# A change to a kernel

A Trainium2 kernel in raw Bass. Each change is traced through the code before it is run; then its result is given, and at the end why.

## The inputs

From the reference program:

~~~python
kernel_name = 'mk_xattn_ffn_d4_seqx_r8_367e93'
~~~

The reference program's inputs, by name, type and shape:

~~~text
x: float32 [4, 512, 128]
ctx_1024: float32 [4, 77, 128]
mask_BxS2_bf1: bool [4, 77]
mask_Bx1xSxS2_fk1: float32 [4, 1, 512, 77]
mask_BxS2_bk0: bool [4, 77]
L0_xattn_Wq: float32 [128, 128]
L0_xattn_bq: float32 [128]
L0_xattn_Wk: float32 [128, 128]
L0_xattn_bk: float32 [128]
L0_xattn_Wv: float32 [128, 128]
L0_xattn_bv: float32 [128]
L0_xattn_Wo: float32 [128, 128]
L0_xattn_bo: float32 [128]
L0_ffn_Wg: float32 [128, 8]
L0_ffn_gamma: float32 [8, 128]
L0_ffn_beta: float32 [8, 128]
L0_ffn_W1: float32 [8, 128, 512]
L0_ffn_b1: float32 [8, 512]
L0_ffn_W2: float32 [8, 512, 128]
L0_ffn_b2: float32 [8, 128]
L1_xattn_ln_x_g: float32 [128]
L1_xattn_ln_x_b: float32 [128]
L1_xattn_ln_l_g: float32 [128]
L1_xattn_ln_l_b: float32 [128]
L1_xattn_qn_g: float32 [64]
L1_xattn_kn_g: float32 [64]
L1_xattn_Wq: float32 [128, 1024]
L1_xattn_Wkv: float32 [128, 2048]
L1_xattn_Wout: float32 [1024, 128]
L1_xattn_bout: float32 [128]
L1_ffn_router_w: float32 [8, 128]
L1_ffn_actor_w1: float32 [50, 128]
L1_ffn_actor_b1: float32 [50]
L1_ffn_actor_w2: float32 [6, 50]
L1_ffn_actor_b2: float32 [6]
L1_ffn_gate_w: float32 [8, 336, 128]
L1_ffn_up_w: float32 [8, 336, 128]
L1_ffn_down_w: float32 [8, 128, 336]
L2_xattn_wq: float32 [128, 128]
L2_xattn_bq: float32 [128]
L2_xattn_wk: float32 [128, 128]
L2_xattn_bk: float32 [128]
L2_xattn_wv: float32 [128, 128]
L2_xattn_bv: float32 [128]
L2_xattn_wo: float32 [128, 128]
L2_xattn_bo: float32 [128]
L2_ffn_P_w: float32 [64, 128]
L2_ffn_U1: float32 [12, 64]
L2_ffn_U2: float32 [12, 64]
L2_ffn_U3: float32 [12, 64]
L2_ffn_W1: float32 [12, 512, 128]
L2_ffn_W2: float32 [12, 128, 512]
L2_ffn_b2: float32 [12, 128]
L3_xattn_ln_gamma: float32 [128]
L3_xattn_ln_beta: float32 [128]
L3_xattn_Wq: float32 [128, 512]
L3_xattn_Wkv: float32 [128, 1024]
L3_xattn_Wout: float32 [512, 128]
L3_ffn_router_w: float32 [128, 8]
L3_ffn_router_b: float32 [8]
L3_ffn_sw1: float32 [128, 256]
L3_ffn_sb1: float32 [256]
L3_ffn_sw2: float32 [256, 128]
L3_ffn_sb2: float32 [128]
L3_ffn_rw1: float32 [8, 128, 256]
L3_ffn_rb1: float32 [8, 256]
L3_ffn_rw2: float32 [8, 256, 128]
L3_ffn_rb2: float32 [8, 128]
~~~

## The kernel

This version passes the check below. Parts that the changes do not touch are left out, as marked.

~~~python
from contextlib import ExitStack
import concourse.bass as bass
from concourse import mybir
F32 = mybir.dt.float32
F32R = mybir.dt.float32r
U8 = mybir.dt.uint8
U32 = mybir.dt.uint32
ALU = mybir.AluOpType
ACT = mybir.ActivationFunctionType
AX = mybir.AxisListType
P = 128
BATCH, SEQ, KEYS = 4, 512, 77
TILES = BATCH * SEQ // P
TPB = SEQ // P
HALVES = 2
NORM_EPS = 1e-5
VECS = {}
# ... lines 18 to 21 left out
ROWS = ["L0_bv", "L0_bo", "L1_bout", "L2_bv", "L2_bo", "L3f_rb", "L1f_b2"]
class Core:
    def __init__(self, nc, ctx, dram, layers):
        self.nc, self.ctx, self.dram, self.layers = nc, ctx, dram, layers
# ... lines 26 to 30 left out
        self.rows = self.sb(ctx, "rows", [P, len(ROWS), P])
# ... lines 32 to 34 left out
        self.one = self.sb(ctx, "one", [P, 1])
        self.count12 = self.sb(ctx, "count12", [P, 12])
    def sb(self, ctx, name, shape, dt=F32):
        return ctx.enter_context(self.nc.sbuf_tensor(f"sb_{name}", shape, dt))
    def sem(self, name):
        return self.nc.alloc_semaphore(name)
# ... lines 41 to 43 left out
    def pair(self, name):
        return [self.sem(f"{name}{u}") for u in range(HALVES)]
    def vec(self, name, i=0):
        at = VECS[name][0] + i
        return self.vecs[:, at:at + 1]
    def row(self, name):
        return self.rows[:, ROWS.index(name), :]
def split_product(pe, out, stationary, moving, start=True, stop=True):
    (sh, sl), (mh, ml) = stationary, moving
    pe.matmul(out, sl, mh, start=start, stop=False)
    pe.matmul(out, sh, ml, start=False, stop=False)
    return pe.matmul(out, sh, mh, start=False, stop=stop)
class InOrder:
    def __init__(self, eng, sem):
        self.eng, self.sem, self.n = eng, sem, 0
    def __call__(self, ins, base=0):
        self.n += 1
        ins.then_inc(self.sem, 1)
        self.eng.wait_ge(self.sem, base + self.n)
def bcast(ap, dims):
# ... lines 64 to 67 left out
    return ap.broadcast_to(shape)
def constants(c):
    nc, d = c.nc, c.dram
    loaded, built = c.sem("loaded"), c.sem("built")
    counts = c.ctx.enter_context(nc.sbuf_tensor("counts", [P, 12], mybir.dt.int32))
    with nc.Block() as block:
        @block.sync
        def _(sp):
            sp.dma_start(c.resid[:], d["x"]).then_inc(loaded, 16)
            sp.dma_start(c.vecs[:], d["vecs"]).then_inc(loaded, 16)
            sp.dma_start(c.rows[:], d["rows"]).then_inc(loaded, 16)
# ... lines 79 to 81 left out
        def _(pool):
# ... lines 83 to 85 left out
            pool.memset(c.one[:], 1.0)
# ... lines 87 to 97 left out
class Norm:
    def __init__(self, c, ctx, tag, inner_eps=None, gain=None, shift=None, banks=0, split=False):
# ... lines 100 to 111 left out
        self.order = c.sem(f"{tag}_norm_order")
        self.var_ready, self.std_ready = c.sem(f"{tag}_var_ready"), c.sem(f"{tag}_std_ready")
        self.scaled, self.turned, self.ready = (c.sem(f"{tag}_{n}") for n in ("norm_scaled", "norm_turned", "norm_ready"))
        self.staged = c.pair(f"{tag}_norm_staged")
        if split:
            self.high, self.low = (c.sb(ctx, f"{tag}_norm_{n}", [P, TILES * P], F32R) for n in ("high", "low"))
            self.parted = c.sem(f"{tag}_norm_parted")
    def vector(self, dve):
# ... lines 120 to 127 left out
        step(dve.tensor_tensor(gap, me, mo, ALU.subtract))
# ... lines 129 to 144 left out
        for b in range(0, BATCH, HALVES):
            if b >= HALVES:
                dve.wait_ge(self.turned, b - HALVES + 1)
            for t in range(TPB):
                n = b * TPB + t
                last = dve.tensor_scalar(self.stage[:, 0, t, :], c.resid[:, n, :], self.mean[:, n:n + 1], scale[:, n:n + 1], ALU.subtract, ALU.mult)
            last.then_inc(self.staged[0], 1)
        for b in range(BATCH if self.split else 0):
            self.wait(dve, b)
            at = slice(b * SEQ, (b + 1) * SEQ)
            step(dve.tensor_copy(self.high[:, at], c.normT[:, at]))
            dve.tensor_tensor(self.low[:, at], c.normT[:, at], self.high[:, at], ALU.subtract).then_inc(self.parted, 1)
# ... lines 157 to 164 left out
    def scalar(self, act):
# ... lines 166 to 172 left out
        for b in range(BATCH):
# ... lines 174 to 179 left out
            out = self.c.normT[:, b * SEQ:(b + 1) * SEQ]
# ... lines 181 to 185 left out
    def wait(self, eng, b=BATCH - 1):
# ... lines 187 to 189 left out
    def parts(self, a, e):
        return self.high[:, a:e], self.low[:, a:e]
def cross_attention(c, tag, H, D, score_scale, mask, **norm_args):
    nc, ps = c.nc, c.ps
    FB = H * D // P
    HB = H // FB
    GROUP = 4
    COLS = P // GROUP if FB == 1 else D
# ... lines 198 to 200 left out
    with ExitStack() as ctx:
# ... lines 202 to 204 left out
        kT = c.sb(ctx, f"{tag}_kT", [P, FB, BATCH * KEYS])
        kdiag = c.sb(ctx, f"{tag}_kdiag", [P, BATCH, FB, HB, KEYS])
        v_all, v_now = c.sb(ctx, f"{tag}_v_all", [KEYS, BATCH, H, COLS]), c.sb(ctx, f"{tag}_v_now", [KEYS, H, COLS])
        qT = c.sb(ctx, f"{tag}_qT", [P, FB, SEQ])
# ... lines 209 to 216 left out
        w_in, mask_in, order, prepared, bias_added = (c.sem(f"{tag}_{n}") for n in ("w_in", "mask_in", "order", "prepared", "bias_added"))
        k_done, kT_ready, kdiag_ready, v_done, v_clear, v_ready, v_placed = (c.sem(f"{tag}_{n}") for n in (
            "k_done", "kT_ready", "kdiag_ready", "v_done", "v_clear", "v_ready", "v_placed"))
        q_done, q_ready, scored, masked, shifted, exped = (c.sem(f"{tag}_{n}") for n in (
            "q_done", "q_ready", "scored", "masked", "shifted", "exped"))
        summed, normed, turned, turn_read, pv_done, mixed_ready, y_done, y_added = (c.sem(f"{tag}_{n}") for n in (
            "summed", "normed", "turned", "turn_read", "pv_done", "mixed_ready", "y_done", "y_added"))
        score_read = shifted if mask is None else masked
        PV, Y, Q = 5, 6, (7, 4)
        if FB == 1:
            K_AT, V_AT, TURN = (0,), Y, 3
# ... lines 228 to 230 left out
        else:
            K_AT, V_AT, TURN = (0, 1, 4, 5), (0, 1, 4, 5), 2
# ... lines 233 to 237 left out
        with nc.Block() as block:
# ... lines 239 to 245 left out
            def _(pool):
                if biased:
                    pool.memset(v_all[:], 0.0).then_inc(v_clear, 1)
                member = c.head16[:].rearrange("p (a g) -> p g a", g=GROUP) if FB == 1 else c.pairsum[:, 0:P:D].unsqueeze(1)
                for j in range(FB):
                    pool.wait_ge(kT_ready, j + 1)
                    for b in range(BATCH):
                        pool.tensor_tensor(kdiag[:, b, j].rearrange("p (g a) k -> p g a k", g=member.shape[1]),
                                           bcast(kT[:, j, b * KEYS:(b + 1) * KEYS], list(member.shape[1:]) + [None]),
# ... lines 255 to 258 left out
                def divide(n, i):
                    for x in range(2):
                        pool.wait_ge(summed, n * 2 + x + 1)
                        half = slice(x * HALF, (x + 1) * HALF)
# ... lines 263 to 272 left out
            def _(pe):
# ... lines 274 to 277 left out
                for b in range(BATCH):
                    if FB > 1:
                        pe.wait_ge(kT_ready, b + 1)
                    at = ps[0:KEYS, V_AT, b * P:(b + 1) * P] if FB == 1 else ps[0:KEYS, V_AT[b], :]
                    pe.matmul(at, c.ctxT[:, b, :], wv[:], start=True, stop=True).then_inc(v_done, 1)
                norm.tensor(pe)
                def queries(b, j):
                    if j >= 2:
                        pe.wait_ge(q_ready, b * FB + j - 1)
                    pe.matmul(ps[:, Q[j % 2], :], wq[:, j * P:(j + 1) * P], c.normT[:, bass.ds(b * SEQ, SEQ)], start=True, stop=True).then_inc(q_done, 1)
                def scores(n, b, i):
# ... lines 289 to 301 left out
                    last.then_inc(scored, 1)
# ... lines 303 to 310 left out
                def product(n, b, i, g):
# ... lines 312 to 314 left out
                    for a in range(GROUP):
# ... lines 316 to 318 left out
                        else:
                            last = pe.matmul(ps[h % 2 * D:(h % 2 + 1) * D, PV, h // 2 * P:(h // 2 + 1) * P], v_now[:, h, :], probT[:, h, :], start=True, stop=True)
# ... lines 321 to 363 left out
            def _(act):
                if biased:
                    act.wait_ge(k_done, 1)
                    act.activation(kT[:, 0, :], ps[:, K_AT[0], 0:BATCH * KEYS], ACT.Identity, bias=c.vec(f"{tag}_bk")).then_inc(kT_ready, 1)
                else:
                    for j in range(FB):
                        act.wait_ge(k_done, j + 1)
                        act.activation(kT[:, j, :], ps[:, K_AT[j], 0:BATCH * KEYS], ACT.Copy).then_inc(kT_ready, 1)
# ... lines 372 to 375 left out
                def queries(b, j):
                    act.wait_ge(q_done, b * FB + j + 1)
                    if biased:
                        act.activation(qT[:, j, :], ps[:, Q[j % 2], :], ACT.Identity, bias=bq[:], scale=score_scale).then_inc(q_ready, 1)
                    else:
                        act.activation(qT[:, j, :], ps[:, Q[j % 2], :], ACT.Copy, scale=score_scale).then_inc(q_ready, 1)
# ... lines 382 to 413 left out
            def _(dve):
# ... lines 415 to 421 left out
                if biased:
                    dve.wait_ge(v_clear, 1)
                    dve.wait_ge(v_done, BATCH)
                    for g in range(GROUP):
                        dve.tensor_tensor(v_all[:].rearrange("k b (g a) v -> k b g a v", g=GROUP)[:, :, g, :, g * D:(g + 1) * D],
# ... lines 427 to 430 left out
                def shift(n, b, i, base):
                    grid = prob[:, i % PROBS, :].rearrange("p (g h k) -> p g h k", g=G, k=KEYS)
                    best = top[:, i % 2, :].rearrange("p (g h) -> p g h", g=G)
                    dve.wait_ge(scored, n + 1)
# ... lines 435 to 445 left out
                    dve.tensor_tensor(grid, source, bcast(best, [None, None, KEYS]), ALU.subtract).then_inc(shifted, 1)
                def add_up(n, i, base):
                    dve.wait_ge(exped, n + 1)
                    for x in range(2):
                        half = slice(x * HALF, (x + 1) * HALF)
# ... lines 451 to 486 left out
class TopK:
# ... lines 488 to 493 left out
    def find(self, dve, step, rows):
        for n in range(TILES):
            last = dve.max(self.top[:, n, :], rows[:, n, :])
        step(last)
        for n in range(TILES):
            last = dve.max_index(self.place[:, n, :], self.top[:, n, :], rows[:, n, :])
# ... lines 500 to 507 left out
class Softmax:
    def __init__(self, c, ctx, tag, n):
# ... lines 510 to 512 left out
        self.shifted, self.exped = c.sem(f"{tag}_rows_shifted"), c.sem(f"{tag}_rows_exped")
    def vector(self, dve, step, rows, lead=None):
        if lead is None:
            step(dve.tensor_reduce(self.lead[:], rows, AX.X, ALU.max))
            lead = self.lead[:]
        dve.tensor_tensor(self.exps[:], rows, bcast(lead, [None, self.n]), ALU.subtract).then_inc(self.shifted, 1)
# ... lines 519 to 525 left out
class TopTwo:
    E, FIRST = 8, 0
    def __init__(self, c, ctx, norm):
        self.c, self.norm = c, norm
        self.wg = c.sb(ctx, "L0f_wg", [P, self.E])
        self.rows = c.sb(ctx, "L0f_rows", [P, TILES, self.E])
# ... lines 532 to 536 left out
        self.w_in, self.scored, self.order = c.sem("L0f_wg_in"), c.sem("L0f_scored"), c.sem("L0f_route_order")
    def sync(self, sp):
        sp.dma_start(self.wg[:], self.c.dram["L0f_wg"]).then_inc(self.w_in, 16)
    def tensor(self, pe):
# ... lines 541 to 543 left out
        last.then_inc(self.scored, 1)
    def scalar(self, act):
        self.soft.scalar(act)
    def vector(self, dve):
        c, norm, step = self.c, self.norm, InOrder(dve, self.order)
        dve.wait_ge(self.scored, 1)
        step(dve.tensor_tensor(self.rows[:], c.ps[:, 7, 0:TILES * self.E].rearrange("p (n e) -> p n e", n=TILES),
                               bcast(norm.std2[:], [None, self.E]), ALU.mult))
        self.top.find(dve, step, self.rows)
# ... lines 553 to 556 left out
        for n in range(TILES):
            last = dve.tensor_scalar(self.own[:, n, :], c.resid[:, n, :], norm.mean[:, n:n + 1], self.total[:, n:n + 1], ALU.subtract, ALU.mult)
        step(last)
        step(dve.tensor_tensor(c.resid[:], c.resid[:], self.own[:], ALU.add))
class Sampled:
    E, FIRST = 8, 0
    HID, KMAX = 50, 6
    def __init__(self, c, ctx, norm):
# ... lines 565 to 569 left out
        self.rows = c.sb(ctx, "L1f_rows", [P, TILES, self.E])
# ... lines 571 to 576 left out
        self.w_in, self.scored, self.order = c.sem("L1f_wr_in"), c.sem("L1f_scored"), c.sem("L1f_route_order")
        self.hid_done, self.hid_ready = c.sem("L1f_actor_done"), c.sem("L1f_actor_ready")
    def sync(self, sp):
        for sb, name in ((self.wr, "L1f_wr"), (self.a1, "L1f_a1"), (self.a2, "L1f_a2")):
            sp.dma_start(sb[:], self.c.dram[name]).then_inc(self.w_in, 16)
    def tensor(self, pe):
# ... lines 583 to 586 left out
        last.then_inc(self.scored, 1)
        for b in range(BATCH):
            pe.matmul(c.ps[0:self.HID, b, :], self.a1[:], c.normT[:, b * SEQ:(b + 1) * SEQ], start=True, stop=True).then_inc(self.hid_done, 1)
# ... lines 590 to 592 left out
        last.then_inc(self.scored, 1)
    def scalar(self, act):
        for b in range(BATCH):
            act.wait_ge(self.hid_done, b + 1)
            act.activation(self.hid[:, b * SEQ:(b + 1) * SEQ], self.c.ps[0:self.HID, b, :], ACT.Gelu_apprx_tanh,
                           bias=self.c.vec("L1f_b1")[0:self.HID]).then_inc(self.hid_ready, 1)
        self.soft.scalar(act)
    def vector(self, dve):
        c, step = self.c, InOrder(dve, self.order)
        step(dve.memset(self.choice[:], -1e30))
        dve.wait_ge(self.scored, 1)
        step(dve.tensor_copy(self.rows[:], c.ps[:, 7, 0:TILES * self.E].rearrange("p (n e) -> p n e", n=TILES)))
        self.soft.vector(dve, step, self.rows[:])
        self.top.find(dve, step, self.soft.exps)
        dve.wait_ge(self.scored, 2)
# ... lines 608 to 616 left out
class TopProbs:
    E, FIRST = 9, 1
    def __init__(self, c, ctx, norm):
        self.c = c
        self.wr = c.sb(ctx, "L3f_wr", [P, 8])
        self.rows = c.sb(ctx, "L3f_rows", [P, TILES, 8])
# ... lines 623 to 625 left out
        self.w_in, self.scored, self.order = c.sem("L3f_wr_in"), c.sem("L3f_scored"), c.sem("L3f_route_order")
    def sync(self, sp):
        sp.dma_start(self.wr[:], self.c.dram["L3f_wr"]).then_inc(self.w_in, 16)
    def tensor(self, pe):
# ... lines 630 to 632 left out
        last.then_inc(self.scored, 1)
    def scalar(self, act):
        self.soft.scalar(act)
    def vector(self, dve):
        c, step = self.c, InOrder(dve, self.order)
        step(dve.memset(self.weight[:], 1.0))
        dve.wait_ge(self.scored, 1)
        step(dve.tensor_tensor(self.rows[:], c.ps[:, 7, 0:TILES * 8].rearrange("p (n e) -> p n e", n=TILES),
                               bcast(c.row("L3f_rb")[:, 0:8], [TILES, None]), ALU.add))
        self.soft.vector(dve, step, self.rows[:])
        self.top.find(dve, step, self.soft.exps)
        self.top.spread(dve, step, self.top.top[:, :, 0:2], self.weight[:, :, 1:9])
def experts(c, tag, router_kind, kind, R, F, inner_eps=None):
# ... lines 646 to 653 left out
    with ExitStack() as ctx:
# ... lines 655 to 657 left out
        PAIRS = E // HALVES
# ... lines 659 to 661 left out
        hid = c.sb(ctx, f"{tag}_hidden", [R, HALVES, F, SEQ])
        w1g = c.sb(ctx, f"{tag}_w1g", [P, HALVES, W1]) if folded else w1
        high, low = (c.sb(ctx, f"{tag}_w1_{n}", [P, HALVES, W1], F32R) for n in ("high", "low"))
        b1 = c.sb(ctx, f"{tag}_b1", [P, HALVES, F]) if folded else None
        gate = c.sb(ctx, f"{tag}_gate", [R, F, SEQ]) if gated else None
        w_in = c.pair(f"{tag}_w_in")
        hid_done, gate_ready, hid_ready = (c.sem(f"{tag}_{n}") for n in ("hid_done", "gate_ready", "hid_ready"))
        out_done, out_added = c.sem(f"{tag}_out_done"), c.pair(f"{tag}_out_added")
        parted, part_order, shift_done, shift_ready = (c.sem(f"{tag}_{n}") for n in ("w1_parted", "w1_part_order", "shift_done", "shift_ready"))
        if not gated:
            b2 = c.sb(ctx, f"{tag}_b2", [E, P])
            weightT = c.sb(ctx, f"{tag}_weightT", [E, SEQ])
            b2_in, wT_done, wT_ready, b2_done, b2_added = (c.sem(f"{tag}_{n}") for n in ("b2_in", "wT_done", "wT_ready", "b2_done", "b2_added"))
        routed = c.sem(f"{tag}_routed")
        MM = 2 if gated else 1
        def steps(eng, make, use, bias=lambda i: None):
            def run(q, us, after, bias=lambda i: None):
                at = [(q, u, b) for u in us for b in range(BATCH)]
                for i, (now, then) in enumerate(zip(at, at[1:] + [after])):
                    if then is not None:
                        make(*then)
                    use(*now)
# ... lines 684 to 689 left out
        with nc.Block() as block:
# ... lines 691 to 710 left out
            def _(pool):
                def part(q, u):
                    e, x = q * HALVES + u, w1[:, u, 0:W1]
                    pool.wait_ge(w_in[u], q * 32 + 32)
                    gain = (w1[:, u, GAIN:GAIN + 1] if folded else c.one[:]).broadcast_to([P, W1])
                    if folded:
                        pool.tensor_tensor(w1g[:, u, :], x, gain, ALU.mult)
                    pool.tensor_tensor(high[:, u, :], x, gain, ALU.mult).then_inc(part_order, 1)
                    pool.wait_ge(part_order, e + 1)
                    pool.tensor_tensor(low[:, u, :], w1g[:, u, 0:W1], high[:, u, :], ALU.subtract).then_inc(parted, 1)
# ... lines 721 to 726 left out
            def _(pe):
                norm.tensor(pe)
                def hidden(q, u, b):
# ... lines 730 to 743 left out
                    for f in range(F):
                        slot = (b * F + f) % SLOTS
                        for m in range(MM):
                            at = slice((m * F + f) * R, (m * F + f + 1) * R)
                            split_product(pe, ps[0:R, m * SLOTS + slot, :], (high[:, u, at], low[:, u, at]),
                                          norm.parts(b * SEQ, (b + 1) * SEQ)).then_inc(hid_done, 1)
# ... lines 750 to 843 left out
                        x = c.resid[:, b * TPB:(b + 1) * TPB, :]
                        dve.wait_ge(b2_done, b + 1)
                        dve.wait_ge(out_added[b % 2], (PAIRS - 1) * HALVES * 2 + (i - b % 2) // 2 + 2)
                        dve.tensor_tensor(x, ps[:, 7, :].rearrange("p (t d) -> p t d", t=TPB), x, ALU.add).then_inc(b2_added, 1)
                        biased[0] += 1
                def results_may_come():
                    for h in range(2):
                        dve.engine_nop().then_inc(out_added[h], 1)
                finish_hidden(0, 0, 0)
                if not gated:
                    results_may_come()
                route.vector(dve)
                dve.engine_nop().then_inc(routed, 1)
                if gated:
                    results_may_come()
                if gated:
                    steps(dve, finish_hidden, add)
                else:
                    steps(dve, finish_hidden, add, bias)
                for h in range(2):
                    dve.wait_ge(out_added[h], E * 2 + 1)
                if not gated:
                    dve.wait_ge(b2_added, BATCH)
def latent_attention(c):
    nc, ps = c.nc, c.ps
    PAIRS, D = 8, 64
    NK = SEQ + KEYS
    KB = 5
    BK = (NK + KB - 1) // KB
    STEPS = 2 * TPB
    TURNS = PAIRS * BATCH
    RING = 4
    AHEAD = 3
    Q, V4, NORMS, Y, V1, KL, KC, NKL = range(STEPS)
    FOR = {Q: 1, V4: 1, NORMS: 1, Y: -1, V1: 1, KL: 2, KC: 2, NKL: 2}
    PROLOGUE = [(KL, 0), (KC, 0), (NKL, 0), (Q, 0), (V4, 0), (NORMS, 0), (V1, 0), (KL, 1), (KC, 1), (NKL, 1)]
    with ExitStack() as ctx:
        norm = Norm(c, ctx, "L1", inner_eps=1e-5, gain=c.vec("L1_lg"), shift=c.vec("L1_lb"))
        keysT = c.sb(ctx, "L1_keysT", [P, BATCH, KB * BK])
        w_all = c.sb(ctx, "L1_w_all", [P, PAIRS + 1, 3, P])
        wq, wk = c.sb(ctx, "L1_wq", [P, P]), c.sb(ctx, "L1_wk", [P, P])
        wo = c.sb(ctx, "L1_wo", [P, PAIRS + 1, P])
        keep, barred = c.sb(ctx, "L1_keep", [P, BATCH, KEYS], U8), c.sb(ctx, "L1_barred", [P, BATCH, KEYS])
        cx, cstage = c.sb(ctx, "L1_cx", [KEYS, BATCH, P]), c.sb(ctx, "L1_cstage", [KEYS, BATCH, P])
# ... lines 888 to 893 stand in the diff
        top, low, sums, rsums = (c.sb(ctx, f"L1_{n}", [P, RING]) for n in ("top", "low", "sums", "rsums"))
        prob, probT = c.sb(ctx, "L1_prob", [P, RING, KB * BK]), c.sb(ctx, "L1_probT", [BK, RING, KB, P])
        mixedT = c.sb(ctx, "L1_mixedT", [P, SEQ])
        w_in, ctx_in, keep_in, filled, tokens_in = (c.sem(f"L1_{n}") for n in ("w_in", "ctx_in", "keep_in", "filled", "tokens_in"))
        corder, cvar_ready, cstd_ready, cstaged, cturned, ctx_ready = (c.sem(f"L1_{n}") for n in (
            "corder", "cvar_ready", "cstd_ready", "cstaged", "cturned", "ctx_ready"))
# ... lines 900 to 905 stand in the diff
        PT = ps[0:BK, 4:6, :].rearrange("p b n -> p (b n)")
        O, side = ps[:, 6, :], ps[:, 7, :]
        def use_of(turn, s):
            return len(PROLOGUE) + turn * STEPS + s
        def squares(turn, kind):
            return turn * 3 + {KL: 1, KC: 2, Q: 3}[kind]
        def scalings(turn, kind):
            return turn * 2 + {NKL: 1, NORMS: 2}[kind]
        def turns(eng, body):
            with eng.Fori(0, PAIRS) as p:
                for b in range(BATCH):
                    body(p, b, p * BATCH + b)
        def batch_of(b, kind):
            return (b + FOR[kind]) % BATCH
        with nc.Block() as block:
            @block.sync
            def _(sp):
                sp.dma_start(cx[:], c.dram["ctx"]).then_inc(ctx_in, 16)
                sp.dma_start(keep[:], c.dram["keep_L1"]).then_inc(keep_in, 16)
                weights = c.dram["L1_w"].rearrange("j p w f -> p j w f")
                sp.dma_start(w_all[:, 0:PAIRS], weights).then_inc(w_in, 16)
                sp.dma_start(w_all[:, PAIRS:PAIRS + 1], weights[:, 0:1]).then_inc(w_in, 16)
                out_rows = c.dram["L1_wo"].rearrange("j p d -> p j d")
                sp.dma_start(wo[:, 1:PAIRS + 1], out_rows).then_inc(w_in, 16)
                sp.dma_start(wo[:, 0:1], out_rows[:, 0:1]).then_inc(w_in, 16)
            @block.gpsimd
            def _(pool):
                pool.memset(q2[:], 0.0)
                pool.memset(prob[:], 0.0)
                pool.memset(v[:, 1], 0.0)
                pool.memset(keysT[:, :, NK:KB * BK], 0.0).then_inc(filled, 1)
                pool.memset(probT[:], 0.0).then_inc(turn_read, 1)
                def take_weights(to, p, kind):
                    pool.tensor_copy(to[:], w_all[:, bass.ds(p, 1), kind].rearrange("p j f -> p (j f)")).then_inc(w_ready, 1)
                pool.wait_ge(w_in, 64)
                take_weights(wk, 0, 1)
                take_weights(wq, 0, 0)
                def scale_keys(turn, w, kind):
# ... lines 944 to 954 stand in the diff
                for s in range(AHEAD - 1):
                    divide(s, s)
                def body(p, b, turn):
                    for s in range(STEPS):
                        if b == 2 and s == 0:
                            pool.wait_ge(side_done, use_of(turn, KC) - STEPS + 1)
                            take_weights(wk, p + 1, 1)
                        if b == 2 and s == 2:
                            pool.wait_ge(side_done, use_of(turn, Q) + 1)
                            take_weights(wq, p + 1, 0)
# ... lines 965 to 970 stand in the diff
            @block.tensor
            def _(pe):
                pe.wait_ge(cstaged, 1)
                for b in range(BATCH):
                    last = pe.transpose(ps[:, 2, b * KEYS:(b + 1) * KEYS], cstage[:, b, :], c.ident[0:KEYS, 0:KEYS])
                last.then_inc(cturned, 1)
                norm.tensor(pe)
                pe.wait_ge(tokens_in, BATCH)
                pe.wait_ge(ctx_ready, 1)
                pe.wait_ge(filled, 1)
                def use_side(kind, at, turn, b, p):
                    if not isinstance(at, int) or at > 0:
                        pe.wait_ge(side_read, at)
                    tokens, context = keysT[:, b, 0:SEQ], keysT[:, b, SEQ:NK]
                    if kind == KL:
                        last = pe.matmul(side, wk[:], tokens, start=True, stop=True)
                    elif kind == KC:
                        last = pe.matmul(side[:, 0:KEYS], wk[:], context, start=True, stop=True)
                    elif kind == Q:
                        last = pe.matmul(side, wq[:], tokens, start=True, stop=True)
                    elif kind == NKL:
                        pe.wait_ge(squared, squares(turn, KL))
                        last = pe.matmul(side, c.pairsum[:], ksq[:, 0:SEQ], start=True, stop=True)
                    elif kind == NORMS:
                        pe.wait_ge(squared, squares(turn, Q))
                        pe.matmul(side[:, 0:KEYS], c.pairsum[:], ksq[:, SEQ:NK], start=True, stop=True)
                        for t in range(TPB):
                            last = pe.matmul(side[:, P + 2 * t:P + 2 * t + 2], qsq[:, t * P:(t + 1) * P], c.pairsum[:, 0:P:D], start=True, stop=True)
                    elif kind == Y:
                        pe.wait_ge(mixed_ready, turn + 2)
                        for t in range(TPB):
                            last = pe.matmul(side[:, t * P:(t + 1) * P], mixedT[:, t * P:(t + 1) * P], wo[:, bass.ds(p, 1)].rearrange("p j d -> p (j d)"),
                                             start=True, stop=True)
                    else:
                        wv = w_all[:, bass.ds(p, 1), 2].rearrange("p j f -> p (j f)")
                        for k in range(KB - 1) if kind == V4 else [KB - 1]:
                            last = pe.matmul(side[0:BK, k % 4 * P:(k % 4 + 1) * P], keysT[:, b, k * BK:(k + 1) * BK], wv, start=True, stop=True)
                    last.then_inc(side_done, 1)
# ... lines 1009 to 1017 stand in the diff
                    for k in range(KB):
                        last = pe.transpose(PT[:, k * P:(k + 1) * P], prob[:, s % RING, k * BK:(k + 1) * BK], c.ident[:])
                    last.then_inc(turned, 1)
                def product(now, t, w):
                    pe.wait_ge(turn_read, now + 1)
                    for k in range(KB):
                        for h in range(2):
                            last = pe.matmul(O[h * D:(h + 1) * D, t * P:(t + 1) * P], v[:, w, k, h * D:(h + 1) * D], probT[:, (2 * t + h) % RING, k, :],
                                             start=(k == 0), stop=(k == KB - 1))
                    if t == TPB - 1:
                        last.then_inc(mix_done, 1)
                pe.wait_ge(w_ready, 2)
                for at, (kind, turn) in enumerate(PROLOGUE):
                    use_side(kind, at, turn, turn, 0)
                for s in range(AHEAD):
                    if s == 2:
                        pe.wait_ge(exped, 1)
                    scores(0, s, 0)
                pe.wait_ge(turn_read, 1)
                pe.matmul(O, probT[:, 0, 0, :], probT[:, 0, 0:4].rearrange("k b t -> k (b t)"), start=True, stop=True)
                def body(p, b, turn):
                    w = b % 2
                    for s in range(STEPS):
                        now = turn * STEPS + s
                        turn_step(now, s)
                        to = s + AHEAD
                        pe.wait_ge(exped, now + AHEAD - 1)
                        scores(turn + to // STEPS, to % STEPS, (b + to // STEPS) % 2)
                        if s == 0:
                            product(now, TPB - 1, 1 - w)
                        elif s % 2 == 0:
                            if s == 2:
                                pe.wait_ge(mixed_ready, turn + 1)
                                pe.wait_ge(side_read, use_of(turn, V1) - STEPS + 1)
                            product(now, s // 2 - 1, w)
                        kind = s
                        if kind == KL and b == 2:
                            pe.wait_ge(w_ready, p * 2 + 3)
                        if kind == Q and b == 3:
                            pe.wait_ge(w_ready, p * 2 + 4)
                        pair = p + (b + FOR[kind]) // BATCH
                        use_side(kind, use_of(turn, s), turn + FOR[kind], batch_of(b, kind), pair + 1 if kind == Y else pair)
                turns(pe, body)
                product(TURNS * STEPS, TPB - 1, 1)
                use_side(Y, use_of(TURNS, 0), TURNS - 1, BATCH - 1, PAIRS)
            @block.scalar
            def _(act):
# ... lines 1065 to 1067 left out
                act.activation(keysT[:, :, SEQ:NK], ps[:, 2, 0:BATCH * KEYS].rearrange("p (b k) -> p b k", b=BATCH), ACT.Identity,
# ... lines 1069 to 1071 left out
                for b in range(BATCH):
                    act.activation(keysT[:, b, 0:SEQ], c.normT[:, b * SEQ:(b + 1) * SEQ], ACT.Copy).then_inc(tokens_in, 1)
                act.preload_act_table_set("natural_log_exp_and_others")
                step = InOrder(act, act_order)
                def square(kind, at, turn, w):
                    if kind == Q:
                        act.wait_ge(side_done, at + 1)
                        act.activation(qsq[:], side, ACT.Square).then_inc(squared, 1)
                    else:
                        act.wait_ge(side_read, at + 1)
                        a, e = (0, SEQ) if kind == KL else (SEQ, NK)
                        act.activation(ksq[:, a:e], kT[:, w, a:e], ACT.Square).then_inc(squared, 1)
                def invert(kind, at, w, base):
                    act.wait_ge(side_read, at + 1)
                    if kind == NKL:
                        step(act.activation(kinv[:, 0:SEQ], kinv[:, 0:SEQ], ACT.Ln), base)
                        act.activation(kinv[:, 0:SEQ], kinv[:, 0:SEQ], ACT.Exp, scale=-0.5).then_inc(kinv_ready, 1)
                    else:
                        act.activation(kinv[:, SEQ:NK], kinv[:, SEQ:NK], ACT.Ln)
                        step(act.activation(qms[:], qms[:], ACT.Ln), base)
                        act.activation(kinv[:, SEQ:NK], kinv[:, SEQ:NK], ACT.Exp, scale=-0.5).then_inc(kinv_ready, 1)
                        act.activation(qinv[:, w, :], qms[:], ACT.Exp, scale=-0.5).then_inc(qinv_ready, 1)
                def exps(now, s, w):
                    i = s % RING
                    act.wait_ge(bounded, now + 1)
                    act.activation(prob[:, i, 0:NK], S[s % 2][:, 0:NK], ACT.Exp, bias=low[:, i:i + 1], scale=qinv[:, w, s:s + 1],
# ... lines 1098 to 1102 left out
                for at, (kind, turn) in enumerate(PROLOGUE[:-1]):
                    if kind in (KL, KC, Q):
                        square(kind, at, turn, turn)
                    if kind in (NKL, NORMS):
                        invert(kind, at, turn, 0)
# ... lines 1108 to 1110 left out
                def body(p, b, turn):
                    step.n = first
                    for s in range(STEPS):
                        at = use_of(turn, s) - 1
                        if s == Q + 1:
                            square(Q, at, turn + 1, None)
# ... lines 1117 to 1122 left out
                        if s == (NKL + 1) % STEPS:
                            invert(NKL, at, None, turn * LINKS)
                        if s == NORMS + 1:
                            invert(NORMS, at, (b + 1) % 2, turn * LINKS)
                        if s in (KL + 1, KC + 1):
                            square(s - 1, at, turn + 2, b % 2)
# ... lines 1129 to 1131 left out
            def _(dve):
# ... lines 1133 to 1140 left out
                cstep(dve.tensor_tensor(gap, cstats[:, :, 1], cstats[:, :, 4], ALU.subtract))
# ... lines 1142 to 1147 left out
                for b in range(BATCH):
                    last = dve.tensor_scalar(cstage[:, b, :], cx[:, b, :], mean[:, b:b + 1], half[:, b:b + 1], ALU.subtract, ALU.mult)
                last.then_inc(cstaged, 1)
                norm.vector(dve)
                dve.wait_ge(keep_in, 16)
                dve.tensor_scalar(barred[:], keep[:], -1.0, 1e30, ALU.add, ALU.mult).then_inc(prepared, 1)
                dve.tensor_tensor(gains[:], c.vec("L1_qg"), c.vec("L1_kg"), ALU.mult).then_inc(prepared, 1)
                dve.wait_ge(prepared, 2)
                dve.tensor_scalar(gains[:], gains[:], D ** -0.5, None, ALU.mult).then_inc(prepared, 1)
                dve.wait_ge(prepared, 3)
                dve.wait_ge(filled, 1)
                step = InOrder(dve, order)
                def bound(turn, s, b, base):
                    w, i = b % 2, s % RING
                    dve.wait_ge(scored, turn * STEPS + s + 1)
                    if s == 0:
                        dve.wait_ge(qinv_ready, turn + 1)
                    masked = S[s % 2][:, SEQ:NK]
                    step(dve.tensor_tensor(masked, masked, barred[:, b, :], ALU.add), base)
                    step(dve.tensor_reduce(top[:, i:i + 1], S[s % 2][:, 0:NK], AX.X, ALU.max), base)
                    dve.tensor_scalar(low[:, i:i + 1], top[:, i:i + 1], qinv[:, w, s:s + 1], -1.0, ALU.mult, ALU.mult).then_inc(bounded, 1)
                def invert_sum(now, s):
                    i = s % RING
                    dve.wait_ge(exped, now + 1)
                    dve.reciprocal(rsums[:, i:i + 1], sums[:, i:i + 1]).then_inc(summed, 1)
                def read_side(kind, at, turn, b):
                    w = b % 2
                    dve.wait_ge(side_done, at + 1)
                    if kind == Y:
                        x = c.resid[:, b * TPB:(b + 1) * TPB, :]
                        last = dve.tensor_tensor(x, side.rearrange("p (t d) -> p t d", t=TPB), x, ALU.add)
                    elif kind == KL:
                        last = dve.tensor_copy(kT[:, w, 0:SEQ], side)
                    elif kind == KC:
                        last = dve.tensor_copy(kT[:, w, SEQ:NK], side[:, 0:KEYS])
                    elif kind == Q:
                        dve.wait_ge(squared, squares(turn, Q))
                        dve.tensor_scalar(q2[0:D, w, 0, :], side[0:D, :], gains[0:D], None, ALU.mult)
                        last = dve.tensor_scalar(q2[D:P, w, 1, :], side[D:P, :], gains[D:P], None, ALU.mult)
                    elif kind == V4:
                        last = dve.tensor_copy(v[:, w, 0:KB - 1, :].rearrange("k b d -> k (b d)"), side[0:BK, :])
                    elif kind == V1:
                        last = dve.tensor_copy(v[:, w, KB - 1, :], side[0:BK, 0:P])
                    elif kind == NKL:
                        last = dve.tensor_scalar(kinv[:, 0:SEQ], side, 1.0 / D, 1e-16, ALU.mult, ALU.max)
                    else:
# ... lines 1194 to 1201 stand in the diff
                    bound(0, s, 0, 0)
                first, LINKS = step.n, 2 * STEPS
                dve.wait_ge(bias_added, 1)
                def body(p, b, turn):
                    step.n = first
                    for s in range(STEPS):
                        kind = (s - 1) % STEPS
                        ahead = FOR[kind] - (s == 0)
                        read_side(kind, use_of(turn, s) - 1, turn + ahead, (b + ahead) % BATCH)
                        to = s + AHEAD - 1
# ... lines 1212 to 1217 stand in the diff
                dve.wait_ge(side_read, use_of(TURNS, 0) + 1)
def mixture_addressed(c):
    nc, ps, tag = c.nc, c.ps, "L2f"
    L, HID, ADDR, K = 12, 512, 64, 3
    FB = HID // P
    TRIO, TRIOS = 3, L // 3
    BANKS = 4
    TURN = 4
    with ExitStack() as ctx:
        norm = Norm(c, ctx, tag, banks=6, split=True)
        pw, um = c.sb(ctx, "L2f_pw", [P, ADDR]), c.sb(ctx, "L2f_u", [ADDR, 3 * L])
        addr = c.sb(ctx, "L2f_addr", [ADDR, TILES * P])
        weightT = addr[0:L]
        rows = c.sb(ctx, "L2f_rows", [P, 3, TILES, L])
        weight = c.sb(ctx, "L2f_weight", [P, 3, TILES, L])
        top = TopK(c, ctx, "L2f", L, K)
        soft = [Softmax(c, ctx, f"L2f{r}", K) for r in range(3)]
        w1, w2 = c.sb(ctx, "L2f_w1", [P, HALVES, HID]), c.sb(ctx, "L2f_w2", [P, HALVES, FB, TRIO * P])
        w1_high, w1_low = (c.sb(ctx, f"L2f_w1_{n}", [P, HALVES, HID], F32R) for n in ("high", "low"))
        w2_high, w2_low = (c.sb(ctx, f"L2f_w2_{n}", [P, HALVES, FB, TRIO * P], F32R) for n in ("high", "low"))
        hidT_high, hidT_low = (c.sb(ctx, f"L2f_hidT_{n}", [P, FB, TILES * P], F32R) for n in ("high", "low"))
        hid = c.sb(ctx, "L2f_hid", [P, TILES, HID])
        b2 = c.sb(ctx, "L2f_b2", [L, P])
        small_in, w1_in, w2_in = c.sem("L2f_small_in"), c.pair("L2f_w1_in"), c.pair("L2f_w2_in")
        addr_done, addr_ready, scored, order = (c.sem(f"L2f_{n}") for n in ("addr_done", "addr_ready", "scored", "order"))
        cleared, first_done, second_done = c.sem("L2f_cleared"), c.sem("L2f_first_done"), c.sem("L2f_second_done")
        first_added = [c.sem(f"L2f_first_added{i}") for i in range(BANKS)]
        second_added = [c.sem(f"L2f_second_added{i}") for i in range(BANKS)]
        gelu_ready, turned, turn_read = (c.sem(f"L2f_{n}") for n in ("gelu_ready", "hid_turned", "turn_read"))
        w1_parted, w2_parted, part_order, high_ready = (c.sem(f"L2f_{n}") for n in ("w1_parted", "w2_parted", "part_order", "high_ready"))
        third_ready, wT_done, wT_ready, b2_done, b2_added = (c.sem(f"L2f_{n}") for n in ("third_ready", "wT_done", "wT_ready", "b2_done", "b2_added"))
        LAG = 3
        turn_weights = {n: n // TPB for n in range(0, TILES, TPB)}
        multiply_biases = {n + 2: n // TPB for n in range(0, TILES, TPB)}
        SIDE = 6
        def turned_block(n):
            return ps[:, TURN + n % 2, :].rearrange("p (f t) -> p f t", f=FB)
        with nc.Block() as block:
            @block.sync
            def _(sp):
                for sb, name in ((pw, "L2f_pw"), (um, "L2f_u"), (b2, "L2f_b2")):
                    sp.dma_start(sb[:], c.dram[name]).then_inc(small_in, 16)
                def load1(e, u):
                    sp.dma_start(w1[:, u, :], c.dram["L2f_w1"][bass.ds(e, 1)].rearrange("e d f -> (e d) f")).then_inc(w1_in[u], 16)
                def load2(g, u):
# ... lines 1263 to 1275 left out
            def _(pool):
                pool.memset(hid[:], 0.0).then_inc(cleared, 1)
                with pool.Fori(0, L // HALVES) as q:
                    for u in range(HALVES):
                        pool.wait_ge(w1_in[u], q * 16 + 16)
                        pool.tensor_tensor(w1_high[:, u, :], w1[:, u, :], c.one[:].broadcast_to([P, HID]), ALU.mult).then_inc(part_order, 1)
                        pool.wait_ge(part_order, q * HALVES + u + 1)
                        pool.tensor_tensor(w1_low[:, u, :], w1[:, u, :], w1_high[:, u, :], ALU.subtract).then_inc(w1_parted, 1)
                with pool.Fori(0, TRIOS // HALVES) as q:
                    for u in range(HALVES):
                        pool.wait_ge(w2_in[u], q * 16 + 16)
                        pool.tensor_tensor(w2_high[:, u], w2[:, u], bcast(c.one[:], [FB, None]).broadcast_to([P, FB, TRIO * P]), ALU.mult).then_inc(part_order, 1)
                        pool.wait_ge(part_order, L + q * HALVES + u + 1)
                        pool.tensor_tensor(w2_low[:, u], w2[:, u], w2_high[:, u], ALU.subtract).then_inc(w2_parted, 1)
            @block.tensor
            def _(pe):
                norm.tensor(pe)
                pe.wait_ge(small_in, 48)
                for b in range(BATCH):
                    norm.wait(pe, b)
                    pe.matmul(ps[0:ADDR, 2 + b, :], pw[:], c.normT[:, b * SEQ:(b + 1) * SEQ], start=True, stop=True).then_inc(addr_done, 1)
# ... lines 1297 to 1299 left out
                last.then_inc(scored, 1)
                norm.wait_parts(pe)
                def first(e, u, n):
                    pe.wait_ge(first_added[n % BANKS], e * (TILES // BANKS) + n // BANKS + 1)
                    split_product(pe, ps[:, n % BANKS, :], norm.parts(n * P, (n + 1) * P), (w1_high[:, u, :], w1_low[:, u, :])).then_inc(first_done, 1)
# ... lines 1305 to 1343 left out
                with pe.Fori(0, TRIOS // HALVES) as q:
                    for u in range(HALVES):
                        pe.wait_ge(w2_parted, q * HALVES + u + 1)
                        for n in range(TILES):
                            pe.wait_ge(second_added[n % BANKS], (q * HALVES + u) * (TILES // BANKS) + n // BANKS + 1)
                            for f in range(FB):
                                at = slice(n * P, (n + 1) * P)
                                last = split_product(pe, ps[:, n % BANKS, 0:TRIO * P], (hidT_high[:, f, at], hidT_low[:, f, at]),
# ... lines 1352 to 1354 left out
            def _(act):
                norm.scalar(act)
                for b in range(BATCH):
                    act.wait_ge(addr_done, b + 1)
                    act.activation(addr[:, b * SEQ:(b + 1) * SEQ], ps[0:ADDR, 2 + b, :], ACT.Copy).then_inc(addr_ready, 1)
                for r in range(3):
                    soft[r].scalar(act)
                for b in range(BATCH):
                    act.wait_ge(wT_done, b + 1)
                    act.activation(weightT[:, b * SEQ:(b + 1) * SEQ], ps[0:L, SIDE + b % 2, :], ACT.Copy).then_inc(wT_ready, 1)
# ... lines 1365 to 1375 left out
            def _(dve):
# ... lines 1377 to 1380 left out
                dve.wait_ge(scored, 1)
                for r in range(3):
                    last = dve.tensor_copy(rows[:, r].rearrange("p (a n) e -> p a n e", a=2),
                                           ps[:, 6:8, :].rearrange("p a (n w) -> p a n w", n=8)[:, :, :, r * L:(r + 1) * L])
                step(last)
                def routed(r):
                    top.find(dve, step, rows[:, r])
# ... lines 1388 to 1394 left out
                def take_turned(n):
                    dve.wait_ge(high_ready, n + 1)
                    at = slice(n * P, (n + 1) * P)
                    dve.tensor_tensor(hidT_low[:, :, at], turned_block(n), hidT_high[:, :, at], ALU.subtract).then_inc(turn_read, 1)
# ... lines 1399 to 1442 left out
def program(nc, dram, out, layers=(0, 8)):
    with ExitStack() as ctx:
# ... lines 1445 to 1460 left out
        stored = c.sem("stored")
# ... lines 1462 to 1466 left out
def laid_out(i):
# ... lines 1468 to 1479 left out
    rows = np.zeros((len(ROWS), P), np.float32)
    for n, k in enumerate(["L0_xattn_bv", "L0_xattn_bo", "L1_xattn_bout", "L2_xattn_bv", "L2_xattn_bo", "L3_ffn_router_b", "L1_ffn_actor_b2"]):
        rows[n, :a[k].size] = a[k]
    E = 8
    packed = lambda w, b, *more: np.concatenate([w, b.reshape(len(b), -1, P).transpose(0, 2, 1), *(m[:, :, None] for m in more)], 2)
    both = lambda n: np.concatenate([a[f"L3_ffn_s{n}"][None], a[f"L3_ffn_r{n}"]])
    ctx = a["ctx_1024"]
    got = {
        "x": a["x"].reshape(TILES, P, P).transpose(1, 0, 2),
        "vecs": np.concatenate([vecs[k] for k in VECS], 1),
        "rows": np.broadcast_to(rows, (P, *rows.shape)),
# ... lines 1491 to 1495 left out
        "keep_L1": np.broadcast_to(a["mask_BxS2_bf1"], (P, BATCH, KEYS)),
        "L3_mask": np.broadcast_to(a["mask_BxS2_bk0"], (P, BATCH, KEYS)),
# ... lines 1498 to 1513 left out
def kernel(**inputs):
# ... lines 1515 to 1522 left out
    return done.results[0]["out"].transpose(1, 0, 2).reshape(BATCH, SEQ, P)
~~~

## The check

Each version is built for the chip and then run in the instruction-level simulator with its race detector on. The run must end, and the outputs must be finite and agree with the reference within bounds. A version can fail by a data race, a semaphore race, a deadlock, NaN or inf, wrong values, a read of memory that it has not written, or a refusal by the build. The simulator fills memory that was never written with NaN and refuses most reads of bytes that still belong to an earlier tile.

## Change 1, to the kernel above

~~~diff
--- before.py
+++ after.py
@@ -888,6 +888,8 @@
         cstats, cwork = c.sb(ctx, "L1_cstats", [KEYS, BATCH, 6]), c.sb(ctx, "L1_cwork", [KEYS, 6, BATCH])
         gains = c.sb(ctx, "L1_gains", [P, 1])
         q2, kT = c.sb(ctx, "L1_q2", [P, 2, 2, SEQ]), c.sb(ctx, "L1_kT", [P, 2, NK])
+        q2_high, q2_low = (c.sb(ctx, f"L1_q2_{n}", [P, 2, 2, SEQ], F32R) for n in ("high", "low"))
+        kT_high, kT_low = (c.sb(ctx, f"L1_kT_{n}", [P, 2, SEQ], F32R) for n in ("high", "low"))
         v, qinv = c.sb(ctx, "L1_v", [BK, 2, KB, P]), c.sb(ctx, "L1_qinv", [P, 2, STEPS])
         ksq, qsq = c.sb(ctx, "L1_ksq", [P, NK]), c.sb(ctx, "L1_qsq", [P, SEQ])
         kinv, qms = c.sb(ctx, "L1_kinv", [P, NK]), c.sb(ctx, "L1_qms", [P, STEPS])
@@ -900,6 +902,7 @@
         order, act_order, prepared, bias_added = (c.sem(f"L1_{n}") for n in ("order", "act_order", "prepared", "bias_added"))
         w_ready, side_done, side_read, squared = (c.sem(f"L1_{n}") for n in ("w_ready", "side_done", "side_read", "squared"))
         kinv_ready, qinv_ready, k_ready = (c.sem(f"L1_{n}") for n in ("kinv_ready", "qinv_ready", "k_ready"))
+        q_high_ready, q_parted, k_high_ready, k_parted = (c.sem(f"L1_{n}") for n in ("q_high_ready", "q_parted", "k_high_ready", "k_parted"))
         scored, bounded, exped, summed, normed, turned, turn_read, mix_done, mixed_ready = (c.sem(f"L1_{n}") for n in (
             "scored", "bounded", "exped", "summed", "normed", "turned", "turn_read", "mix_done", "mixed_ready"))
         S = [ps[:, 2 * i:2 * i + 2, :].rearrange("p b n -> p (b n)") for i in range(2)]
@@ -944,11 +947,21 @@
                     a, e = (0, SEQ) if kind == NKL else (SEQ, NK)
                     pool.wait_ge(kinv_ready, scalings(turn, kind))
                     pool.tensor_tensor(kT[:, w, a:e], kT[:, w, a:e], kinv[:, a:e], ALU.mult).then_inc(k_ready, 1)
+                def high_queries(turn, w, use):
+                    pool.wait_ge(side_read, use + 1)
+                    for h in range(2):
+                        pool.tensor_tensor(q2_high[:, w, h], q2[:, w, h], c.one[:].broadcast_to([P, SEQ]), ALU.mult).then_inc(q_high_ready, 1)
+                def low_queries(turn, w, h):
+                    pool.wait_ge(q_high_ready, turn * 2 + h + 1)
+                    pool.tensor_tensor(q2_low[:, w, h], q2[:, w, h], q2_high[:, w, h], ALU.subtract).then_inc(q_parted, 1)
                 def divide(now, s):
                     pool.wait_ge(summed, now + 1)
                     x = prob[:, s % RING, 0:NK]
                     pool.tensor_tensor(x, x, rsums[:, s % RING:s % RING + 1].broadcast_to([P, NK]), ALU.mult).then_inc(normed, 1)
                 scale_keys(0, 0, NKL)
+                high_queries(0, 0, PROLOGUE.index((Q, 0)))
+                for h in range(2):
+                    low_queries(0, 0, h)
                 scale_keys(0, 0, NORMS)
                 norm.wait(pool)
                 pool.tensor_tensor(c.resid[:], c.resid[:], bcast(c.row("L1_bout"), [TILES, None]), ALU.add).then_inc(bias_added, 1)
@@ -965,6 +978,10 @@
                         divide(turn * STEPS + s + AHEAD - 1, s + AHEAD - 1)
                         if s == 1:
                             scale_keys(turn + 1, (b + 1) % 2, NKL)
+                        if s == 2:
+                            high_queries(turn + 1, (b + 1) % 2, use_of(turn, Q))
+                        if s in (3, 4):
+                            low_queries(turn + 1, (b + 1) % 2, s - 3)
                         if s == 4:
                             scale_keys(turn + 1, (b + 1) % 2, NORMS)
                 turns(pool, body)
@@ -1009,9 +1026,11 @@
                 def scores(turn, s, w):
                     if s == 0:
                         pe.wait_ge(k_ready, scalings(turn, NORMS))
-                    q = q2[:, w, s % 2, s // 2 * P:(s // 2 + 1) * P]
-                    pe.matmul(S[s % 2][:, 0:SEQ], q, kT[:, w, 0:SEQ], start=True, stop=True)
-                    pe.matmul(S[s % 2][:, SEQ:NK], q, kT[:, w, SEQ:NK], start=True, stop=True).then_inc(scored, 1)
+                        pe.wait_ge(k_parted, turn + 1)
+                        pe.wait_ge(q_parted, turn * 2 + 2)
+                    at = slice(s // 2 * P, (s // 2 + 1) * P)
+                    split_product(pe, S[s % 2][:, 0:SEQ], (q2_high[:, w, s % 2, at], q2_low[:, w, s % 2, at]), (kT_high[:, w], kT_low[:, w]))
+                    pe.matmul(S[s % 2][:, SEQ:NK], q2[:, w, s % 2, at], kT[:, w, SEQ:NK], start=True, stop=True).then_inc(scored, 1)
                 def turn_step(now, s):
                     pe.wait_ge(normed, now + 1)
                     pe.wait_ge(turn_read, now + 1)
@@ -1194,8 +1213,17 @@
                         dve.tensor_scalar(kinv[:, SEQ:NK], side[:, 0:KEYS], 1.0 / D, 1e-16, ALU.mult, ALU.max)
                         last = dve.tensor_scalar(qms[:], side[:, P:P + STEPS], 1.0 / D, 1e-16, ALU.mult, ALU.max)
                     last.then_inc(side_read, 1)
+                def high_keys(turn, w):
+                    dve.wait_ge(k_ready, scalings(turn, NKL))
+                    dve.tensor_copy(kT_high[:, w], kT[:, w, 0:SEQ]).then_inc(k_high_ready, 1)
+                def low_keys(turn, w):
+                    dve.wait_ge(k_high_ready, turn + 1)
+                    dve.tensor_tensor(kT_low[:, w], kT[:, w, 0:SEQ], kT_high[:, w], ALU.subtract).then_inc(k_parted, 1)
                 for at, (kind, turn) in enumerate(PROLOGUE[:-1]):
                     read_side(kind, at, turn, turn)
+                    if (kind, turn) == (NORMS, 0):
+                        high_keys(0, 0)
+                        low_keys(0, 0)
                 for s in range(AHEAD):
                     if s > 0:
                         invert_sum(s - 1, s - 1)
@@ -1212,6 +1240,10 @@
                         invert_sum(turn * STEPS + to, to)
                         to = s + AHEAD
                         bound(turn + to // STEPS, to % STEPS, (b + to // STEPS) % BATCH, turn * LINKS)
+                        if s == 2:
+                            high_keys(turn + 1, (b + 1) % 2)
+                        if s == 3:
+                            low_keys(turn + 1, (b + 1) % 2)
                 turns(dve, body)
                 read_side(NKL, use_of(TURNS, 0) - 1, TURNS + 1, 1)
                 read_side(Y, use_of(TURNS, 0), TURNS - 1, BATCH - 1)
~~~

### Trace

1. The hunks in order.
- Buffers: `q2_high`, `q2_low` of [P,2,2,512] and `kT_high`, `kT_low` of [P,2,512], all F32R.
- Semaphores: `q_high_ready, q_parted, k_high_ready, k_parted`.
- Pool definitions: `high_queries`, `low_queries`; calls between the two prologue `scale_keys`.
- Pool body: calls at s = 2, 3, 4.
- PE `scores`: two more waits at s == 0; the token product becomes `split_product` into `S[s%2][:, 0:SEQ]`; the context product still reads `q2` and `kT`.
- DVE definitions and prologue: `high_keys`, `low_keys`, called after `(NORMS, 0)`.
- DVE body: calls at s = 2 and 3.

2. Space. The q pair adds 2 × 8192 bytes and the k pair 2 × 4096, so 24 KiB per partition. The printed L1 buffers (keysT 9440, w_all 13824, prob 9440, probT 10240, q2 8192 and smaller ones) come to about 80 KiB. Residual, normT, rows and the norm buffers add some tens more. The Trainium skill's SBUF page gives about 208 KiB usable, so the margin is wide.

3. Operand legality. Pool writes F32R from fp32 times `c.one[:].broadcast_to([P, SEQ])`, the form `experts` uses for `high`. Each `q2[:, w, h]` is [P,512], so the shapes agree. `c.one` is memset in the earlier `constants` block. The low parts take an fp32 and an F32R input, all in SBUF. DVE copies [P,512] to F32R, also in SBUF. On PE the stationary is [P,128] and the moving operand [P,512], F32R on both sides. The output is 512 fp32, exactly one bank: S[0] is banks 0 and 1, S[1] banks 2 and 3. The context product falls in the next bank, so its `start=True` cannot clear the bits of the token group.

4. Prologue queries. PROLOGUE indices: KL0=0, KC0=1, NKL0=2, Q0=3, V4=4, NORMS0=5, V1=6, KL1=7, KC1=8, NKL1=9. `high_queries(0, 0, 3)` waits `side_read` ≥ 4; DVE increments `side_read` once per use, after the writes of q2, so 4 means Q0 has been stored. Are the zero halves of q2 ordered for Pool's read? Pool's own `pool.memset(q2[:], 0.0)` comes before the memset that raises `filled`; each core is FIFO, DVE waits `filled` ≥ 1 before any `side_read`, and Pool then waits on that. The zeros have landed.
`low_queries(0,0,h)` waits `q_high_ready` ≥ 1, then ≥ 2; the two high products raise it to exactly those. `q_parted` reaches 2, and PE asks `turn * 2 + 2` = 2.

5. Prologue keys. After read 5, DVE has raised `side_read` to 6. `high_keys(0,0)` waits `k_ready` ≥ `scalings(0, NKL)` = 1. Pool's first `scale_keys(0, 0, NKL)` gives that after `kinv_ready` ≥ 1, which ACT's `invert(NKL)` gives after `side_read` ≥ 3. Could DVE's stop here hold ACT or Pool in a circle? ACT squares Q0 on `side_done` ≥ 4, reached before; Pool's scaling needs weights loaded by DMA and that ACT result, nothing later from DVE. So DVE goes on. `low_keys` waits `k_high_ready` ≥ 1, its own copy, and raises `k_parted` to 1; PE at turn 0 asks `turn + 1` = 1. PE's use 9 wants `side_read` ≥ 9, which DVE supplies from the nine prologue reads.

6. Body counts. At trip turn: Pool s=1 brings `k_ready` to 2turn+3; DVE s=2 asks `scalings(turn+1, NKL)` = 2turn+3. `k_high_ready` becomes turn+2 and the wait is turn+2. `k_parted` becomes turn+2. Pool s=2 waits `side_read` ≥ `use_of(turn,Q)+1`, which DVE gives at s=1, where `kind` is 0. `q_high_ready` goes to 2turn+4; the waits at s=3 and 4 are 2turn+3 and 2turn+4. `q_parted` reaches 2turn+4. PE at s=5 calls `scores(turn+1, 0, ...)` and asks `k_parted` ≥ turn+2 and `q_parted` ≥ 2turn+4. At turn 0 these are 2 and 4; at turn 15, 17 and 34; at turn 31, 33 and 66. The last trip still runs every producer, since none is conditional. Each semaphore has one incrementing engine, in program order.

7. Deadlock in the body. DVE s=2 waits for Pool s=1. Pool s=1 runs `divide(turn*8+3)`, whose `summed` turn*8+4 comes from DVE's `invert_sum` at s=1, already issued; its `scale_keys` needs ACT's invert at s=0, fed by DVE's NKL read at s=0. Neither leads back to DVE s=2. Pool s=4 needs `summed` turn*8+7 from DVE s=4, which needs `bound(turn,6)` at DVE s=3, on `scores(turn,6)` issued by PE at s=3. DVE's reads at s=4 need PE's use at s=3. PE halts at s=5 only, so all are ahead of it. ACT lines 1117 to 1122 are left out; the printed waits close no circle.

8. WAR on the key parts. DVE at turn writes `kT_high[:, (b+1)%2]`, last read by `scores(turn-1, 7)`. At s=2 DVE has already run `bound(turn,5)`, which waits `scored` ≥ turn*8+6; all of turn-1's products are counted there, and matmuls complete in order. The `scored` increment sits on the context matmul after the split, so it covers the split too. The write at s=3 comes later still.

9. WAR on the query parts. Pool at s=2 first runs `divide(turn*8+4)`, waiting `summed` ≥ turn*8+5. That follows `exped`, `bounded` and `scored` up to turn*8+5, past every product of turn-1. So q2_high and q2_low are free.

10. The sources. Can DVE overwrite q2 while Pool still reads? At turn s=1 DVE writes parity (b+1)%2, last parted for turn-1; `scores(turn-1,0)` waited for both `q_parted` increments, and DVE has waited for `scored` beyond it. Can kT be overwritten under `low_keys`? The KL read at s=6 of turn writes parity b%2, whose parts DVE itself took one trip before; `scores(turn, 0)` waited for `k_parted`, so these columns and the context columns are guarded by `bound(turn,7)` at s=4. PE's direct read of `q2` is ordered through `q_parted`, which Pool raises after waiting `side_read`.

11. Values. high·high + high·low + low·high drops only low·low, the same product used for hidden layers. `split_product` receives q as stationary and k as moving, matching the former `pe.matmul(..., q, kT...)`. Parity w and half `s % 2` select the same queries, and `kT` is scaled before being parted.

12. Weighing. No fault was found in counts, ordering, space or operands. The riskiest access is Pool's rewriting of `q2_high` at s=2 while PE may read it; `pool.wait_ge(summed, now + 1)` in the preceding `divide` closes it. The remaining doubt is the left-out ACT lines and accuracy. The forecast is a pass.

Verdict before the run: it passes the check (chance of passing: 87 in 100).

### Result

The version passed the check.

## Why change 1 passed

A near version failed with a data race:

~~~text
RaceCondition: Serialization hazard (Pool instruction with Q7 core 4 reading SBUF partitions 64-79 then Pool instruction with Q7 core 0 reading SBUF partitions 64-79): the earlier instruction is Pool instruction #88 and engine Pool is only synchronized with Pool instructions through #87 when the current instruction issues; two Q7 cores both reading, or both writing, the same 16 SBUF partitions at the same time can corrupt data and hang the Pool engine (seen on trn2 hardware). Make the Pool engine wait for the earlier instruction's completion before it issues the current one.
Earlier instruction:
[cut]
~~~

From that version to this one:

~~~diff
--- before.py
+++ after.py
@@ -935,6 +935,4 @@
             def _(pool):
                 pool.memset(q2[:], 0.0)
-                pool.memset(q2_high[:].bitcast(F32), 0.0)
-                pool.memset(q2_low[:].bitcast(F32), 0.0)
                 pool.memset(prob[:], 0.0)
                 pool.memset(v[:, 1], 0.0)
@@ -953,10 +951,8 @@
                     pool.wait_ge(side_read, use + 1)
                     for h in range(2):
-                        rows = slice(h * D, (h + 1) * D)
-                        pool.tensor_tensor(q2_high[rows, w, h], q2[rows, w, h], c.one[rows].broadcast_to([D, SEQ]), ALU.mult).then_inc(q_high_ready, 1)
+                        pool.tensor_tensor(q2_high[:, w, h], q2[:, w, h], c.one[:].broadcast_to([P, SEQ]), ALU.mult).then_inc(q_high_ready, 1)
                 def low_queries(turn, w, h):
-                    rows = slice(h * D, (h + 1) * D)
                     pool.wait_ge(q_high_ready, turn * 2 + h + 1)
-                    pool.tensor_tensor(q2_low[rows, w, h], q2[rows, w, h], q2_high[rows, w, h], ALU.subtract).then_inc(q_parted, 1)
+                    pool.tensor_tensor(q2_low[:, w, h], q2[:, w, h], q2_high[:, w, h], ALU.subtract).then_inc(q_parted, 1)
                 def divide(now, s):
                     pool.wait_ge(summed, now + 1)
~~~

The place most easily broken is Pool's own queue. Pool never waits on `k_ready` or `normed`, so a full-height `scale_keys` or `divide` may still be running on some Q7 cores when the next Pool instruction starts.

The near version cut operands with `rows = slice(h * D, (h + 1) * D)`. With h = 1 they start at partition 64, and cores are counted from the start partition, so core 0 reads 64-79. In an operand that starts at 0, those partitions belong to core 4. The message reports that meeting: core 4 reading 64-79 in #88, then core 0, with Pool synchronized only through #87. The part of it printed here names no source line. Likely #88 is a full-height product such as `scale_keys(0, 0, NKL)`, and the later one an h = 1 part.

The passing lines, `q2_high[:, w, h], q2[:, w, h], c.one[:]` and their twins in `low_queries`, start at 0, as do the block's other printed Pool operands. Each core keeps its own partitions, and the GPSIMD is strict FIFO per Q7 (Trainium skill).

Full height also writes the zero halves of the parts from the zeroed `q2`, so the dropped memsets are not needed.

On a chip. No chip run of this version is shown, and a pass in the simulator leaves that open.

The trace in hindsight. The forecast was right, but no step tested Pool instructions against each other across Q7 cores. Step 3 comes nearest: it gives `q2[:, w, h]` as [P,512] but draws nothing from the start partition. Step 4's "each core is FIFO" is used only for the memsets.

Steps 4 to 6 and 8 to 10 recount correctly and close the semaphore and reuse risks.

Step 7, "PE halts at s=5 only", is false: `turn_step` waits on `normed` and `turn_read` at every s; the new waits fall at s = 5.

Step 2 estimated the unprinted buffers and step 7 passed over left-out ACT lines. The pass settles space, deadlock and accuracy for this check. Step 12 ranked Pool's rewriting of `q2_high` under PE's reads riskiest, while the near version's failure was among Pool reads.

To carry over. When Pool tensor instructions are added, list the start partition of every operand on that queue. Where an operand starting at 64 follows one starting at 0 over the same partitions, look for a Pool wait on the earlier one's completion.
